# A change to a kernel

A Trainium2 kernel in raw Bass. Each change is traced through the code before it is run; then its result is given, and at the end why.

## The inputs

From the reference program:

~~~python
kernel_name = 'mk_recurrent_d1_jaxref_r4_dee1c3'
_drawn_inputs = setup_inputs
def setup_inputs(seed: int=0):
    np.random.seed(seed)
    _w = jnp.asarray
    def _L0_attn_setup():
        import jax, jax.numpy as jnp
        import numpy as np
        B, S, H = (4, 512, 512)
        key = jax.random.key(seed)
        k1, k2, k3 = jax.random.split(key, 3)
        xav_qkv = float(np.sqrt(6.0 / (H + 3 * H)))
        xav_out = float(np.sqrt(6.0 / (H + H)))
        return {'hidden_states': jax.random.normal(k1, (B, S, H), dtype=jnp.float32), 'w_qkv': jax.random.uniform(k2, (3 * H, H), minval=-xav_qkv, maxval=xav_qkv, dtype=jnp.float32), 'b_qkv': jnp.zeros((3 * H,), dtype=jnp.float32), 'w_out': jax.random.uniform(k3, (H, H), minval=-xav_out, maxval=xav_out, dtype=jnp.float32), 'b_out': jnp.zeros((H,), dtype=jnp.float32)}
    _L0_attn_in = _L0_attn_setup()
    def _L0_ffn_setup():
        import jax, jax.numpy as jnp
        import numpy as np
        TOP_K = 2
        EPS = 1e-06
        key = jax.random.key(seed)
        ks = jax.random.split(key, 5)
        B, S, D, E = (4, 512, 512, 8)
        sd = 1.0 / np.sqrt(D)
        return {'x': jax.random.normal(ks[0], (B, S, D), jnp.float32), 'router_w': jax.random.normal(ks[1], (D, E), jnp.float32) * sd, 'router_b': jnp.zeros((E,), jnp.float32), 'expert_w': jax.random.normal(ks[2], (E, D, D), jnp.float32) * sd, 'expert_b': jnp.zeros((E, D), jnp.float32), 'proj_w': jax.random.normal(ks[3], (D, D), jnp.float32) * sd, 'proj_b': jnp.zeros((D,), jnp.float32), 'norm_w': jnp.ones((D,), jnp.float32)}
    _L0_ffn_in = _L0_ffn_setup()
    _d = {'L0_attn_hidden_states': _L0_attn_in['hidden_states'], 'L0_attn_w_qkv': _L0_attn_in['w_qkv'], 'L0_attn_b_qkv': _L0_attn_in['b_qkv'], 'L0_attn_w_out': _L0_attn_in['w_out'], 'L0_attn_b_out': _L0_attn_in['b_out'], 'L0_ffn_router_w': _L0_ffn_in['router_w'], 'L0_ffn_router_b': _L0_ffn_in['router_b'], 'L0_ffn_expert_w': _L0_ffn_in['expert_w'], 'L0_ffn_expert_b': _L0_ffn_in['expert_b'], 'L0_ffn_proj_w': _L0_ffn_in['proj_w'], 'L0_ffn_proj_b': _L0_ffn_in['proj_b'], 'L0_ffn_norm_w': _L0_ffn_in['norm_w']}
    _x0 = _d['L0_attn_hidden_states']
    _d['L0_attn_hidden_states'] = jax.random.normal(jax.random.fold_in(jax.random.key(seed), 1), (2, 1024, 512), dtype=_x0.dtype)
    del _x0
    return _d
def setup_inputs(seed=0):
    import zlib
    import numpy as np
    out = dict(_drawn_inputs(seed))
    spreads = {'L0_attn_b_qkv': (0.0, 0.1),
     'L0_attn_b_out': (0.0, 0.1),
     'L0_ffn_router_b': (0.0, 0.446),
     'L0_ffn_expert_b': (0.0, 0.8),
     'L0_ffn_proj_b': (0.0, 0.387),
     'L0_ffn_norm_w': (1.0, 0.2)}
    factors = {}
    for name, (base, spread) in spreads.items():
        noise = np.random.default_rng([zlib.crc32(name.encode()), seed]).standard_normal(out[name].shape)
        drawn = base * np.exp(spread * noise) if base else spread * noise
        out[name] = jnp.asarray(drawn.astype(out[name].dtype))
    for name, factor in factors.items():
        out[name] = (out[name] * factor).astype(out[name].dtype)
    return out
~~~

## The kernel

This version passes the check below. Parts that the changes do not touch are left out, as marked.

~~~python
from contextlib import ExitStack
import concourse.bass as bass
from concourse import mybir
P = 128
F32 = mybir.dt.float32
F32R = mybir.dt.float32r
I32 = mybir.dt.int32
ALU = mybir.AluOpType
ACT = mybir.ActivationFunctionType
AX = mybir.AxisListType
ds = bass.ds
LN_EPS = 1e-5
RMS_EPS = 1e-6
RSQRT_SEED = float(0x5F3759DF)
class Chain:
    def __init__(self, eng, sem):
        self.eng, self.sem, self.base, self.k, self.total = eng, sem, 0, 0, 0
# ... lines 18 to 21 left out
    def enter(self, turn, steps):
        self.total = self.base + self.k
        self.base, self.k, self.steps = self.total + turn * steps, 0, steps
    def leave(self, turns):
        assert self.k == self.steps, (self.k, self.steps)
        self.base, self.k = self.total + turns * self.steps, 0
def gated_attention_moe(nc, x, w_qkv, b_qkv, w_out_t, b_out, router_w, router_b,
                        expert_w, expert_b, proj_w, proj_b, norm_w, out):
    B, S, D = x.shape
    E = router_w.shape[1]
    T = B * S
    KC = D // P
    G = T // P
    GB = S // P
    QB = 4
    NB = GB // QB
    NP = E + 2
    SLOT_TILES = 2 * T // P + E
    R, RY = 4, 8
    SPLITS = (0, 1, 2, E - 1, 3, 4, 5, 6, E)
    EARLY = 4
    SCALE = float(D) ** -0.5
    assert D == KC * P == 512 and GB % QB == 0 and SLOT_TILES % 2 == 0
    x_v = x.rearrange("b (t p) h -> b p t h", p=P)
    x_g = x.rearrange("b (t p) h -> (b t) p h", p=P)
    out_g = out.rearrange("b (t p) h -> (b t) p h", p=P)
    wqkv_v = w_qkv.rearrange("(w c p) h -> w p c h", w=3, p=P)
    wout_v = w_out_t.rearrange("(c p) n -> p c n", p=P)
# ... lines 50 to 52 left out
    s_d = nc.dram_tensor("s_scratch", (T, D), F32).ap()
# ... lines 54 to 56 left out
    s_g = s_d.rearrange("(g p) h -> g p h", p=P)
    y_g = y_d.rearrange("(g p) h -> g p h", p=P)
    with ExitStack() as ctx:
        def sb(name, shape, dt=F32, stack=ctx):
            return stack.enter_context(nc.sbuf_tensor(name, shape, dt))
        def sem(name):
            return ctx.enter_context(nc.semaphore(name))
        def sems(name, n):
            return [sem(f"{name}{i}") for i in range(n)]
        ident = sb("ident", [P, P])
        ones = sb("ones", [P, P])
# ... lines 68 to 73 left out
        bcols = sb("bcols", [P, 3, KC])
        tb = sb("tb", [P, KC])
        stats = sb("stats", [P, GB, 6])
# ... lines 77 to 80 left out
        rw = sb("rw", [P, KC, NP])
        rw_hl = sb("rw_hl", [P, KC, 2, NP], F32R)
        rb_bc = sb("rb_bc", [P, NP])
        sbias = sb("sbias", [P, D])
# ... lines 85 to 97 left out
        xb = sb("xb", [P, GB, D])
        wraw = xb[:, :, :].rearrange("p (a c) n -> p a c n", a=2)
        xn = sb("xn", [P, 2, D])
        with ExitStack() as a:
# ... lines 102 to 114 left out
            prob = sb("prob", [P, S], F32, a)
            so = sb("so", [P, 2, D], F32, a)
        with ExitStack() as a:
            raw = [sb(f"raw_{n}", [P, KC, D], F32, a) for n in ("q", "k", "v", "o")]
        with ExitStack() as a:
            sb("raw_qk", [P, 2, KC, D], F32, a)
            xb1 = sb("xb1", [P, GB, D], F32, a)
        xbs = (xb, xb1)
        assert B == 2 and GB == 2 * KC
        with ExitStack() as a:
            W = sb("W", [P, E, 2, KC, D], F32R, a)
            bias_e = sb("bias_e", [P, E, D], F32, a)
# ... lines 127 to 130 left out
        with ExitStack() as a:
            xf = sb("xf", [P, G - R, D], F32, a)
            sf = sb("sf", [P, G - R, D], F32, a)
            yy = sb("yy", [P, G, D], F32, a)
            y1 = sb("y1", [P, RY, D], F32, a)
            y2 = sb("y2", [P, RY, D], F32, a)
            comb = sb("comb", [P, R, D], F32, a)
# ... lines 138 to 143 left out
        x_at = lambda g: xb[:, g, :] if g < R else xf[:, g - R, :]
        s_at = lambda g: xb[:, R + g, :] if g < R else sf[:, g - R, :]
        rows = (xn[:, 0, :], xn[:, 1, :], xg[:, 0, :], xg[:, 1, :])
# ... lines 147 to 152 stand in the diff
            starts = sb("starts", [P, 2, 2 * E], F32, a)
            slots = sb("slots", [P, SLOT_TILES, E], F32, a)
# ... lines 155 to 162 stand in the diff
        fold = sem("fold")
        fold_h = sem("fold_h")
# ... lines 165 to 170 stand in the diff
        xn_st = sems("xn_st", 2)
        t_done = sem("t_done")
# ... lines 173 to 182 left out
        ab_read = sem("ab_read")
        s_done = sem("s_done")
# ... lines 185 to 189 left out
        so_st = sems("so_st", 2)
# ... lines 191 to 197 left out
        we_in = sems("we_in", 2)
        wr_in = sems("wr_in", 2)
# ... lines 200 to 203 left out
        be_in = sem("be_in")
        ix_in = sem("ix_in")
        xg_in = sems("xg_in", 4)
# ... lines 207 to 210 left out
        y_st = sems("y_st", 2)
        fin_x = sems("fin_x", G // R)
        fin_s = sems("fin_s", G // R)
# ... lines 214 to 216 left out
        y_in = sems("y_in", RY)
        y1_done = sem("y1_done")
        c_done = sem("c_done")
# ... lines 220 to 223 left out
        sq_d = sem("sq_d")
        z_done = sem("z_done")
# ... lines 226 to 238 stand in the diff
            return (we_in[k % 2], 16 * (k // 2 + 1)) if k < BY_POOL else (wr_in[k % 2], 16 * ((k - BY_POOL) // 2 + 1))
        def load_raw(eng, k):
            e = SPLITS[k]
            eng.dma_start(wraw[:, k % 2, :, :], expert_v[e] if e < E else proj_v).then_inc(raw_in(k)[0], 16)
        def halves(m):
            k, c = EARLY + m // 2, slice(m % 2 * KC // 2, (m % 2 + 1) * KC // 2)
# ... lines 245 to 247 left out
        def rsqrt(eng, link, r, v, t):
            link(eng.tensor_scalar(r.bitcast(I32), v.bitcast(I32), -0.5, RSQRT_SEED, ALU.mult, ALU.add))
            for _ in range(3):
                link(eng.tensor_tensor(t, r, r, ALU.mult))
                link(eng.tensor_tensor(t, t, v, ALU.mult))
                link(eng.tensor_scalar(t, t, -0.5, 1.5, ALU.mult, ALU.add))
                link(eng.tensor_tensor(r, r, t, ALU.mult))
        @block.sync
# ... lines 256 to 268 stand in the diff
                    .then_inc(x_in[h], 16)
            for b in range(B):
                with sp.Fori(0, GB // 2) as i:
                    for h in range(2):
# ... lines 273 to 283 stand in the diff
                    .then_inc(y_st[h], 16)
            for i in range(PEEL):
# ... lines 286 to 298 stand in the diff
                .then_inc(vec2_in, 16)
            for n in range(1, G // R):
                w, at = slice(R * n, R * n + R), slice(R * n - R, R * n)
                if n > 1:
                    sp.wait_ge(c_done, R * (n - 1))
                sp.dma_start(xf[:, at, :], x_all[:, w, :]).then_inc(fin_x[n], 16)
# ... lines 305 to 311 stand in the diff
                sp.wait_ge(xn_st[q], 8 * G)
                sp.wait_ge(y_st[q], 8 * SLOT_TILES)
        @block.gpsimd
        def _(pool):
            link = Chain(pool, pl)
            pool.memset(ones[:, :], 1.0).then_inc(const, 1)
            link(pool.memset(ident[:, :], 0.0))
            pool.affine_select(out=ident[:, :], in_=ident[:, :], compare_op=ALU.not_equal, fill=1.0,
                               base=0, pattern=[[-1, P]], channel_multiplier=1).then_inc(const, 1)
            pool.wait_ge(const, 1)
            pool.affine_select(out=tri[:, :], in_=ones[:, :], compare_op=ALU.is_gt, fill=0.0,
                               base=0, pattern=[[1, P]], channel_multiplier=-1).then_inc(const, 1)
            pool.iota(rank8[:, :, :], [[0, G], [-1, E]], base=E, channel_multiplier=0,
                      allow_small_or_imprecise_dtypes=True).then_inc(const, 1)
            pool.iota(thr[:, :, :], [[0, E], [P, G]], base=0, channel_multiplier=0,
                      allow_small_or_imprecise_dtypes=True).then_inc(const, 1)
            pool.iota(slot_i[:, :, :], [[1, SLOT_TILES], [0, E]], base=0, channel_multiplier=0,
                      allow_small_or_imprecise_dtypes=True).then_inc(const, 1)
# ... lines 330 to 342 stand in the diff
            pool.wait_ge(routed, 1)
            pool.wait_ge(zero_out, 16)
# ... lines 345 to 348 left out
            def early_low(k):
                e = SPLITS[k]
                pool.wait_ge(e_hi, k + 1)
                pool.tensor_tensor(W[:, e, 1, :, :], wraw[:, k % 2, :, :], W[:, e, 0, :, :], ALU.subtract)\
# ... lines 353 to 362 stand in the diff
                pool.indirect_dma_start(rows[q], None, xn_d,
                                        bass.IndirectOffsetOnAxis(idx[:, q:q + 1], 0)).then_inc(xg_in[q], 16)
            for q in range(2):
                pool.wait_ge(xn_st[q], 8 * G)
# ... lines 367 to 376 stand in the diff
            with pool.Fori(0, SLOT_TILES // 4 - 1) as i:
                link.enter(i, 4)
# ... lines 379 to 381 left out
            link.leave(SLOT_TILES // 4 - 1)
            for q in range(2):
                pool.wait_ge(y_st[q], 8 * SLOT_TILES)
            def gather_y(g, q):
                for n, y in enumerate((y1, y2)):
                    pool.indirect_dma_start(y[:, q, :], None, y_d,
# ... lines 388 to 418 stand in the diff
                nc.scalar.copy(dst, sc[:, (n % 4) // 2, n % 2, :]).then_inc(fold_h, 1)
            for n in range(KC):
                fold_high(n)
            for b in range(B):
                def hi(g, t, h):
                    act.wait_ge(t_done, g + 1)
                    nc.scalar.copy(st_h[:, h, :, :], tp[:, h, :, :]).then_inc(hi_done, 1)
                    act.wait_ge(hi_done, g + 1)
                    nc.scalar.copy(xt_h[:, :, ds(t * P, P)], st_h[:, h, :, :]).then_inc(xh_done, 1)
                def v_hi(g, t, h):
                    act.wait_ge(ab_full, 24 * b + t + 1)
                    nc.scalar.copy(v_h[:, ds(t, 1), :].rearrange("p a n -> p (a n)"), ab[:, h, :]).then_inc(ab_hi, 1)
# ... lines 431 to 433 left out
                with act.Fori(0, GB // 2 - 1) as i:
                    for h in range(2):
                        v_hi(g0 + 2 * i + h, 2 * i + h, h)
# ... lines 437 to 448 stand in the diff
                    act.wait_ge(*raw_in(k))
                    nc.scalar.copy(W[:, e, 0, :, :], wraw[:, k % 2, :, :]).then_inc(e_hi, 1)
                def attention_block(i, route_here=False, tail=False):
                    for c in range(KC):
                        act.wait_ge(ab_full, 24 * b + 8 + 8 * i + c + 1)
                        nc.scalar.activation(t_h[:, c, :], ab[:, c % 2, :], ACT.Identity, bias=tb[:, c:c + 1])\
                            .then_inc(ab_hi, 1)
                    def pt_split(j):
                        act.wait_ge(ptr_done, 1 + g0 + QB * i + j + 1)
                        nc.scalar.copy(pt_h[:, j % 2, :, :], tp[:, :, :, :].rearrange("p a c n -> p (a c) n"))\
                            .then_inc(pt_hi, 1)
                    for j in range(QB):
# ... lines 461 to 464 left out
                        act.wait_ge(mx, g0 + QB * i + j + 1)
                        act.wait_ge(ptr_done, g0 + QB * i + j + 1)
# ... lines 467 to 480 left out
            def g_split(i, h):
                act.wait_ge(g_t, i + 1)
                nc.scalar.copy(st_h[:, h, :, :], tp[:, h, :, :]).then_inc(g_hi, 1)
            def silu(i, h):
                act.wait_ge(ab_read, 2 + 24 * B + i + 1)
                nc.scalar.activation(yt[:, h, :], yt[:, h, :], ACT.Silu).then_inc(silu_d, 1)
            def w_high(m):
                k, whole, high, _ = halves(m)
                act.wait_ge(*raw_in(k))
                nc.scalar.copy(high, whole).then_inc(w_hi, 1)
            def load_next(k):
                act.wait_ge(w_lo, 2 * (k - 1 - EARLY))
                load_raw(act, k)
            act.wait_ge(s_done, G)
# ... lines 495 to 498 left out
            act.wait_ge(ab_full, 24 * B)
# ... lines 500 to 518 left out
            def normalise(g):
                act.wait_ge(fin_x[g // R], 16)
                nc.scalar.activation(yy[:, g, :], x_at(g), ACT.Identity, bias=shift[:, g:g + 1],
                                     scale=rstd[:, g:g + 1]).then_inc(xn_back, 1)
            def c_split(g):
                act.wait_ge(c_t, g + 1)
                nc.scalar.copy(st_h[:, g % 2, :, :], tp[:, g % 2, :, :]).then_inc(c_hi, 1)
            def squares(g):
                act.wait_ge(ab_read, 2 + 24 * B + SLOT_TILES + g + 1)
# ... lines 528 to 534 stand in the diff
            act.wait_ge(vec2_in, 32)
            nc.scalar.copy(pb_h[:, :], pb[:, :]).then_inc(pb_hi, 1)
# ... lines 537 to 541 left out
        def _(dve):
            link = Chain(dve, dv)
# ... lines 544 to 562 stand in the diff
                ve, vo = stats[:, :, 2], stats[:, :, 5]
                m, r = mean[:, g0:g0 + GB], rstd[:, g0:g0 + GB]
# ... lines 565 to 567 left out
                link(vec.tensor_tensor(v, ve, vo, ALU.add))
                link(vec.tensor_scalar(a, a, 0.25, LN_EPS, ALU.mult, ALU.add))
                link(vec.scalar_tensor_tensor(v, v, 1.0 / D, a, ALU.mult, ALU.add))
                link(vec.tensor_tensor(m, me, mo, ALU.add))
# ... lines 572 to 574 left out
            def normalise(b, t, h, first=False):
                g = GB * b + t
                if not first:
                    dve.wait_ge(t_done, g - 1)
                    dve.wait_ge(xn_st[h], 8 * (g - h))
                vec.tensor_scalar(xn[:, h, :], xbs[b][:, ds(t, 1), :].rearrange("p a n -> p (a n)"),
                                  mean[:, ds(g, 1)], rstd[:, ds(g, 1)], ALU.subtract, ALU.mult).then_inc(xn_ready, 1)
            def lo(b, t, h):
# ... lines 583 to 586 left out
                vec.tensor_copy(xt_l[:, :, ds(t * P, P)], st_l[:, h, :, :]).then_inc(xl_done, 1)
            def read_logits(b):
# ... lines 589 to 591 left out
                link(vec.tensor_reduce(L, two.rearrange("p (t a n) -> p t n a", t=GB, a=2), AX.X, ALU.add))
                link(vec.tensor_tensor(L, L, rb_bc[:, :].unsqueeze(1).to_broadcast([P, GB, NP]), ALU.add))
                dve.sem_inc(lg_read, 1)
            def v_lo(b, t, h):
                dve.wait_ge(ab_hi, 16 * b + t + 1)
                vec.tensor_tensor(v_l[:, ds(t, 1), :].rearrange("p a n -> p (a n)"), ab[:, h, :],
                                  v_h[:, ds(t, 1), :].rearrange("p a n -> p (a n)"), ALU.subtract).then_inc(ab_read, 1)
            def fold_low(n):
                dve.wait_ge(fold_h, n + 1)
# ... lines 601 to 615 stand in the diff
                wide = lambda n: route[:, n, :, :]
                per_token = lambda v: v.unsqueeze(2).to_broadcast([P, G, E])
                def best(values, top, last, onehot):
# ... lines 619 to 621 left out
                    link(vec.tensor_reduce(last, wide(0), AX.X, ALU.max))
                    link(vec.tensor_tensor(onehot, rank8[:, :, :], per_token(last), ALU.is_equal))
                best(L, row(0), row(1), wide(1))
                link(vec.scalar_tensor_tensor(wide(2), wide(1), -3e38, L, ALU.mult, ALU.add))
                best(wide(2), row(2), row(1), wide(3))
                vec.tensor_tensor(wide(4), wide(1), wide(3), ALU.add).then_inc(a_done, 1)
# ... lines 628 to 652 left out
                n_tiles, first = small[:, 8, 0:E], small[:, 11, 0:E]
# ... lines 654 to 671 left out
                for onehot, pos in ((wide(1), pos1), (wide(3), pos2)):
                    link(vec.tensor_tensor(wide(8), wide(7), onehot, ALU.mult))
                    link(vec.tensor_reduce(row(1), wide(8), AX.X, ALU.add))
                    link(vec.tensor_copy(pos[:, :], row(1)))
                    at, cell = row(2).bitcast(I32), (cell1 if pos is pos1 else cell2)
                    link(vec.tensor_scalar(at, pos[:, :], P - 1, None, ALU.bitwise_and))
                    link(vec.tensor_scalar(cell[:, :], pos[:, :], P.bit_length() - 1, None, ALU.logical_shift_right))
                    link(vec.scalar_tensor_tensor(cell[:, :], at, float(SLOT_TILES), cell[:, :], ALU.mult, ALU.add))
# ... lines 680 to 685 left out
            batch_stats(0)
            normalise(0, 0, 0, True)
# ... lines 688 to 694 stand in the diff
                with dve.Fori(0, GB // 2 - 1) as i:
                    for h in range(2):
# ... lines 697 to 702 left out
                    v_lo(b, GB - 2 + h, h)
                if b + 1 < B:
# ... lines 705 to 710 stand in the diff
                    normalise(b + 1, 1, 1)
                    fold_low(KC + 3)
                    read_logits(b)
                def attention_block(i, routing=None, tail=False):
# ... lines 715 to 717 left out
                    for c in range(KC):
                        dve.wait_ge(ab_hi, 16 * b + 8 + KC * i + c + 1)
                        vec.scalar_tensor_tensor(t_l[:, c, :], ab[:, c % 2, :], tb[:, c:c + 1], t_h[:, c, :],
                                                 ALU.add, ALU.subtract).then_inc(ab_read, 1)
# ... lines 722 to 724 left out
                    def row_max(j):
                        n = g0 + QB * i + j
                        key = logits[:, ds(n, 1), E:E + 1].rearrange("p a n -> p (a n)")
                        dve.wait_ge(s_done, n + 1)
# ... lines 729 to 732 left out
                    def pt_low(j):
                        dve.wait_ge(pt_hi, g0 + QB * i + j + 1)
                        vec.tensor_tensor(pt_l[:, j % 2, :, :], tp[:, :, :, :].rearrange("p a c n -> p (a c) n"),
                                          pt_h[:, j % 2, :, :], ALU.subtract).then_inc(pt_lo, 1)
                    def attn_out(j):
                        dve.wait_ge(ab_full, 24 * b + 8 + 8 * i + 4 + j + 1)
                        link(vec.reciprocal(small[:, 4 + j, 3:4], small[:, 4 + j, 2:3]))
                        dve.wait_ge(so_st[j % 2], 8 * g0 + 32 * i + 16 * (j // 2) + 16)
                        vec.scalar_tensor_tensor(so[:, j % 2, :], ab[:, j % 2, :], small[:, 4 + j, 3:4], sbias[:, :],
                                                 ALU.mult, ALU.add).then_inc(ab_read, 1)
# ... lines 743 to 776 left out
            def add_bias(i, h, first=False):
                e = dve.value_load(texp[0:1, ds(i, 1)], min_val=0, max_val=E - 1)
                dve.wait_ge(ab_full, 24 * B + i + 1)
                if not first:
                    dve.wait_ge(y_st[h], 8 * (i - h))
                vec.tensor_tensor(yt[:, h, :], ab[:, h, :], bias_e[:, ds(e, 1), :].rearrange("p a n -> p (a n)"),
                                  ALU.add).then_inc(ab_read, 1)
            g_low(0, 0)
            for i in range(PEEL):
                g_low(i + 1, (i + 1) % 2)
                if i == 0:
                    for q in range(2):
                        dve.wait_ge(so_st[q], 16 + 8 * G)
                    dve.wait_ge(be_in, 16)
# ... lines 791 to 800 left out
            def combine(g):
                q = g % RY
                dve.wait_ge(y1_done, g + 1)
                vec.scalar_tensor_tensor(comb[:, g % R, :], y2[:, q, :], w2[:, g:g + 1], y1[:, q, :],
                                         ALU.mult, ALU.add).then_inc(c_done, 1)
# ... lines 806 to 809 left out
            def add_product(g):
                dve.wait_ge(xn_back, g + 1)
                dve.wait_ge(ab_full, 24 * B + SLOT_TILES + g + 1)
                vec.tensor_tensor(yy[:, g, :], ab[:, g % 2, :], yy[:, g, :], ALU.add).then_inc(ab_read, 1)
            def weigh(g):
                dve.wait_ge(sq_d, g + 1)
                vec.tensor_tensor(yy[:, g, :], yy[:, g, :], nrm_bc[:, :], ALU.mult).then_inc(z_done, 1)
            def times_s(g):
# ... lines 818 to 823 stand in the diff
            for step in range(-1, G + LAG):
                for lag, do in ((-1, combine), (0, c_low), (1, add_product), (LAG, times_s), (2, weigh)):
# ... lines 826 to 828 left out
        def _(pe):
# ... lines 830 to 833 left out
            def transpose_tile(src, h):
                for c in range(KC):
# ... lines 836 to 862 stand in the diff
                    pe.wait_ge(xn_ready, g + 1)
                    if not first:
                        pe.wait_ge(lo_done, g - 1)
                    transpose_tile(xn[:, h, :], h).then_inc(t_done, 1)
                def tile_product(g, t, h):
                    pe.wait_ge(lo_done, g + 1)
                    pe.wait_ge(ab_read, 24 * b + t + 1)
                    for c in range(KC):
                        last = product(ab[:, h, :], st_h[:, h, c, :], st_l[:, h, c, :],
                                       nw_h[:, c, :], nw_l[:, c, :], c == 0, c == KC - 1)
# ... lines 873 to 881 stand in the diff
                with pe.Fori(1, GB // 2 - 1) as i:
                    for h in range(2):
                        turn(g0 + 2 * i + h + 1, 1 - h)
                        tile_product(g0 + 2 * i + h, 2 * i + h, h)
# ... lines 886 to 892 stand in the diff
                for m in range(2):
                    keys = slice(m * 512, (m + 1) * 512)
                    logits_t = tp[:, m, :, :].rearrange("p c n -> p (c n)")
                    for c in range(KC):
                        both = rw_hl[:, c, :, :].rearrange("p a n -> p (a n)")
                        last = nc.tensor.matmul(logits_t[0:2 * NP, :], both, xt_h[:, c, keys], start=(c == 0),
# ... lines 899 to 905 left out
                last.then_inc(rt_done, 1)
                def turn_logits():
                    pe.wait_ge(lt_out, b + 1)
                    for t in range(GB):
                        last = nc.tensor.transpose(tp[:, 0, :, :].rearrange("p c n -> p (c n)")[:, 2 * NP * t:2 * NP * (t + 1)],
# ... lines 911 to 917 stand in the diff
                    pe.wait_ge(a_done, 1)
                    chosen = route[:, 4, :, :].rearrange("p g e -> p (g e)")
                    for m, w in enumerate((tri, ones)):
# ... lines 921 to 927 stand in the diff
                        a = g0 + QB * i + j
                        pe.wait_ge(exp_done, a + 1)
                        for c in range(KC):
                            if j == 0:
                                pe.wait_ge(ab_read, use + 2 + c + 1)
                            for m in range(2):
                                last = product(sc[:, j % 2, m, :], t_h[:, c, j * P:(j + 1) * P],
# ... lines 935 to 937 left out
                        last.then_inc(s_done, 1)
                    def turn_probs(j):
                        a = g0 + QB * i + j
                        pe.wait_ge(exp_done, a + 3)
                        pe.wait_ge(pt_lo, a + 1)
                        transpose_tile(prob[:, 0:KC * P], 0)
                        transpose_tile(prob[:, KC * P:2 * KC * P], 1).then_inc(ptr_done, 1)
                    def attend(j):
                        a = g0 + QB * i + j
                        pe.wait_ge(pt_lo, a + 2)
                        pe.wait_ge(ab_read, use + KC + j + 1)
                        for c in range(GB):
                            last = product(ab[:, j % 2, :], pt_h[:, j % 2, c, :], pt_l[:, j % 2, c, :],
                                           v_h[:, c, :], v_l[:, c, :], c == 0, c == GB - 1)
                        last.then_inc(ab_full, 1)
                    for n in range(KC):
                        pe.wait_ge(ab_read, use + n + 1)
                        for c in range(KC):
                            w = slice(n * P, (n + 1) * P)
                            q = ds(i * (QB * P), QB * P)
                            last = product(ab[:, n % 2, :], mw_h[:, c, w], mw_l[:, c, w], xt_h[:, c, q], xt_l[:, c, q],
                                           c == 0, c == KC - 1)
                        last.then_inc(ab_full, 1)
# ... lines 961 to 991 left out
            def expert(i, h):
                e = pe.value_load(texp[0:1, ds(i, 1)], min_val=0, max_val=E - 1)
                pe.wait_ge(g_lo, i + 1)
                pe.wait_ge(ab_read, 24 * B + i + 1)
                for c in range(KC):
                    rh = W[:, ds(e, 1), 0, c, :].rearrange("p a n -> p (a n)")
                    rl = W[:, ds(e, 1), 1, c, :].rearrange("p a n -> p (a n)")
                    last = product(ab[:, h, :], st_h[:, h, c, :], st_l[:, h, c, :], rh, rl, c == 0, c == KC - 1)
                last.then_inc(ab_full, 1)
# ... lines 1001 to 1003 left out
            for i in range(PEEL):
                turn_rows(i + 1, (i + 1) % 4, (i + 1) // 4, i == 0)
                if i == 0:
                    pe.wait_ge(e_lo, EARLY)
                elif i in SPLITS[EARLY:]:
                    pe.wait_ge(w_lo, 2 * (SPLITS.index(i) + 1 - EARLY))
# ... lines 1010 to 1018 left out
            def turn_comb(g):
                pe.wait_ge(c_done, g + 1)
# ... lines 1021 to 1023 left out
            def project(g):
# ... lines 1025 to 1029 left out
                for c in range(KC):
                    last = product(ab[:, h, :], st_h[:, h, c, :], st_l[:, h, c, :],
# ... lines 1032 to 1042 left out
def kernel(**inputs):
# ... lines 1044 to 1048 left out
    D = x.shape[-1]
# ... lines 1050 to 1070 left out
~~~

## The check

Each version is built for the chip and then run in the instruction-level simulator with its race detector on. The run must end, and the outputs must be finite and agree with the reference within bounds. A version can fail by a data race, a semaphore race, a deadlock, NaN or inf, wrong values, a read of memory that it has not written, or a refusal by the build. The simulator fills memory that was never written with NaN and refuses most reads of bytes that still belong to an earlier tile.

## Change 1, to the kernel above

~~~diff
--- before.py
+++ after.py
@@ -147,6 +147,7 @@
         bvb = prob[:, 0:KC * P].rearrange("p (c n) -> p c n", c=KC)
         bo_bc = so[:, 0, :]
         prod = so[:, 1, 0:KC]
+        bias_rows = prob[0:1, 0:2 * D]
         with ExitStack() as a:
             route = sb("route", [P, 10, G, E], F32, a)
             padded = sb("padded", [P, 2, 2 * G, E], F32, a)
@@ -155,8 +156,10 @@
         sc = ctx.enter_context(nc.psum_tensor("sc", [P, 2, 2, 512], F32))
         tp = ctx.enter_context(nc.psum_tensor("tp", [P, 2, KC, P], F32))
         ab = ctx.enter_context(nc.psum_tensor("ab", [P, 2, D], F32))
-        w_in = sems("w_in", 4)
+        vo_in = sems("vo_in", KC)
+        qk_in = sems("qk_in", 2)
         vec_in = sem("vec_in")
+        rw_in = sem("rw_in")
         x_in = sems("x_in", 2)
         const = sem("const")
         zero_out = sem("zero_out")
@@ -165,6 +168,7 @@
         fold_l = sem("fold_l")
         pre = sem("pre")
         vecs = sem("vecs")
+        rows_out = sem("rows_out")
         pre_done = sem("pre_done")
         dv = sem("dv")
         xn_ready = sem("xn_ready")
@@ -226,13 +230,15 @@
         r_done = sem("r_done")
         g_done = sem("g_done")
         m_done = sem("m_done")
-        o_done = sem("o_done")
+        o_done = sems("o_done", 2)
         o_st = sem("o_st")
         cnt_read = sem("cnt_read")
         block = ctx.enter_context(nc.Block())
         BY_POOL = 6
         LATE = 2 * (len(SPLITS) - EARLY)
         AHEAD = 4
+        RMS = ((0, 4), (4, 8), (8, 12), (12, 14), (14, 16))
+        assert G == 16
         LAG = 8
         PEEL = E
         def raw_in(k):
@@ -256,13 +262,14 @@
         def _(sp):
             sp.sem_inc(so_st[0], 16)
             sp.sem_inc(so_st[1], 16)
-            for n in (2, 3):
-                sp.dma_start(raw[n][:, :, :], wqkv_v[n] if n < 3 else wout_v).then_inc(w_in[n], 16)
+            for c in range(KC):
+                sp.dma_start(raw[2][:, c, :], wqkv_v[2][:, c, :]).then_inc(vo_in[c], 16)
+                sp.dma_start(raw[3][:, c, :], wout_v[:, c, :]).then_inc(vo_in[c], 16)
             for h in range(2):
                 sp.dma_start(xb[:, h * GB // 2:(h + 1) * GB // 2, :], x_v[0][:, h * GB // 2:(h + 1) * GB // 2, :])\
                     .then_inc(x_in[h], 16)
             for n in (0, 1):
-                sp.dma_start(raw[n][:, :, :], wqkv_v[n]).then_inc(w_in[n], 16)
+                sp.dma_start(raw[n][:, :, :], wqkv_v[n]).then_inc(qk_in[n], 16)
             sp.wait_ge(vecs, 1)
             for h in range(2):
                 sp.dma_start(xb1[:, h * GB // 2:(h + 1) * GB // 2, :], x_v[1][:, h * GB // 2:(h + 1) * GB // 2, :])\
@@ -273,11 +280,20 @@
                         sp.wait_ge(xn_ready, GB * b + 2 * i + h + 1)
                         sp.dma_start(xn_g[ds(GB * b + 2 * i + h, 1), :, :].rearrange("a p n -> p (a n)"),
                                      xn[:, h, :]).then_inc(xn_st[h], 16)
-                with sp.Fori(0, NB) as i:
+                def store_out(i, j):
+                    sp.wait_ge(ab_read, 2 + 24 * b + 8 + 8 * i + 4 + j + 1)
+                    sp.dma_start(s_g[ds(GB * b + QB * i + j, 1), :, :].rearrange("a p n -> p (a n)"),
+                                 so[:, j % 2, :]).then_inc(so_st[j % 2], 16)
+                with sp.Fori(0, NB if b + 1 < B else NB - 1) as i:
                     for j in range(QB):
-                        sp.wait_ge(ab_read, 2 + 24 * b + 8 + 8 * i + 4 + j + 1)
-                        sp.dma_start(s_g[ds(GB * b + QB * i + j, 1), :, :].rearrange("a p n -> p (a n)"),
-                                     so[:, j % 2, :]).then_inc(so_st[j % 2], 16)
+                        store_out(i, j)
+            for j in range(QB):
+                if j == 1:
+                    sp.wait_ge(s_done, G)
+                    sp.dma_start(bias_e[:, :, :].rearrange("p e f -> p (e f)"),
+                                 expert_b.rearrange("e f -> (e f)").rearrange("(a n) -> a n", a=1)
+                                 .to_broadcast([P, E * D])).then_inc(be_in, 16)
+                store_out(NB - 1, j)
             def store_y(i, h):
                 sp.wait_ge(silu_d, i + 1)
                 sp.dma_start(y_g[ds(i, 1), :, :].rearrange("a p n -> p (a n)"), yt[:, h, :])\
@@ -286,13 +302,13 @@
                 store_y(i, i % 2)
             x_all, s_all = (v.rearrange("g p n -> p g n") for v in (x_g, s_g))
             sp.wait_ge(w_lo, LATE)
-            for q in range(2):
-                sp.wait_ge(so_st[q], 16 + 8 * G)
             sp.dma_start(xb[:, 0:R, :], x_all[:, 0:R, :]).then_inc(fin_x[0], 16)
-            sp.dma_start(xb[:, R:2 * R, :], s_all[:, 0:R, :]).then_inc(fin_s[0], 16)
             with sp.Fori(PEEL // 2, SLOT_TILES // 2) as i:
                 for h in range(2):
                     store_y(2 * i + h, h)
+            for q in range(2):
+                sp.wait_ge(so_st[q], 16 + 8 * G)
+            sp.dma_start(xb[:, R:2 * R, :], s_all[:, 0:R, :]).then_inc(fin_s[0], 16)
             sp.wait_ge(ab_full, 24 * B + SLOT_TILES)
             sp.dma_start(pb[:, :], proj_b.rearrange("(a n) -> a n", a=1)).then_inc(vec2_in, 16)
             sp.dma_start(nrm_bc[:, :], norm_w.rearrange("(a n) -> a n", a=1).to_broadcast([P, D]))\
@@ -305,7 +321,7 @@
                 sp.wait_ge(c_done, R * (n - 1) + 2)
                 sp.dma_start(sf[:, at, :], s_all[:, w, :]).then_inc(fin_s[n], 16)
             for g in range(G):
-                sp.wait_ge(o_done, g + 1)
+                sp.wait_ge(o_done[g % 2], g // 2 + 1)
                 sp.dma_start(out_g[g], yy[:, g, :]).then_inc(o_st, 16)
             sp.wait_ge(o_st, 16 * G)
             for q in range(2):
@@ -330,13 +346,11 @@
             pool.iota(ids[:, :], [[P, G]], base=0, channel_multiplier=1).then_inc(const, 1)
             link(pool.memset(zeros[:, :], 0))
             pool.dma_start(tab_d.rearrange("(p i) a -> p (i a)", p=P), zeros[:, :]).then_inc(zero_out, 16)
-            pool.dma_start(bcols[:, :, :], b_qkv).then_inc(vec_in, 16)
-            pool.dma_start(bo_bc, b_out.rearrange("(a n) -> a n", a=1).to_broadcast([P, D])).then_inc(vec_in, 16)
             link(pool.memset(rw[:, :, :], 0.0))
             link(pool.memset(rb_bc[:, :], 0.0))
-            pool.dma_start(rw[:, :, 0:E], router_w.rearrange("(c p) e -> p c e", p=P)).then_inc(vec_in, 16)
+            pool.dma_start(rw[:, :, 0:E], router_w.rearrange("(c p) e -> p c e", p=P)).then_inc(rw_in, 16)
             pool.dma_start(rb_bc[:, 0:E], router_b.rearrange("(a n) -> a n", a=1).to_broadcast([P, E]))\
-                .then_inc(vec_in, 16)
+                .then_inc(rw_in, 16)
             pool.wait_ge(xn_ready, GB)
             for k in range(2):
                 load_raw(pool, k)
@@ -353,10 +367,11 @@
                     .then_inc(e_lo, 1)
                 pool.wait_ge(e_lo, k + 1)
                 load_raw(pool, k + 2)
-            for k in range(EARLY):
+            for k in range(2):
                 early_low(k)
             pool.wait_ge(scat, 32 * G)
             pool.dma_start(token[:, :], tab_d.rearrange("(p i) a -> p (i a)", p=P)).then_inc(ix_in, 16)
+            early_low(2)
             def gather(i, q):
                 link(pool.tensor_copy(idx[:, q:q + 1], token[:, ds(i, 1)]))
                 pool.nop(nofuse=True)
@@ -367,10 +382,7 @@
             pool.wait_ge(ix_in, 16)
             gather(0, 0)
             gather(1, 1)
-            pool.wait_ge(s_done, G)
-            pool.dma_start(bias_e[:, :, :].rearrange("p e f -> p (e f)"),
-                           expert_b.rearrange("e f -> (e f)").rearrange("(a n) -> a n", a=1)
-                           .to_broadcast([P, E * D])).then_inc(be_in, 16)
+            early_low(3)
             pool.wait_ge(ptr_done, 1 + G)
             gather(2, 2)
             gather(3, 3)
@@ -388,31 +400,30 @@
                                             bass.IndirectOffsetOnAxis((pos1, pos2)[n][:, g:g + 1], 0))\
                         .then_inc(y_in[q], 16)
             def inverse_rms(n):
-                w = slice(R * n, R * n + R)
-                pool.wait_ge(sq_d, R * n + R)
+                w = slice(*RMS[n])
+                pool.wait_ge(sq_d, w.stop)
                 link(pool.tensor_scalar(small[:, 1, w], small[:, 0, w], 1.0 / D, RMS_EPS, ALU.mult, ALU.add))
                 rsqrt(pool, link, small[:, 2, w], small[:, 1, w], small[:, 3, w])
                 pool.sem_inc(r_done, 1)
             def add_x(g):
                 pool.wait_ge(m_done, g + 1)
-                pool.tensor_tensor(yy[:, g, :], yy[:, g, :], x_at(g), ALU.add).then_inc(o_done, 1)
+                pool.tensor_tensor(yy[:, g, :], yy[:, g, :], x_at(g), ALU.add).then_inc(o_done[g % 2], 1)
             for g in range(G):
                 if g >= RY:
                     pool.wait_ge(c_done, g - RY + 1)
                 gather_y(g, g % RY)
                 if g == RY + R + 1:
                     inverse_rms(0)
-            for n in range(1, G // R):
-                for q in range(2):
-                    add_x(R * (n - 1) + q)
-                inverse_rms(n)
-                for q in range(2, R):
-                    add_x(R * (n - 1) + q)
-            for q in range(R):
-                add_x(G - R + q)
+            for g in range(G - 1):
+                for n in range(1, len(RMS)):
+                    if g == RMS[n][0] - 2:
+                        inverse_rms(n)
+                add_x(g)
         @block.scalar
         def _(act):
             act.sem_inc(exp_done, 2)
+            act.dma_start(bcols[:, :, :], b_qkv).then_inc(vec_in, 16)
+            act.dma_start(bo_bc, b_out.rearrange("(a n) -> a n", a=1).to_broadcast([P, D])).then_inc(vec_in, 16)
             def fold_high(n):
                 act.wait_ge(fold, n + 1)
                 dst = (nw_h if n < KC else mw_h)[:, n % KC, :]
@@ -437,12 +448,14 @@
                         hi(g0 + 2 * i + h + 2, 2 * i + h + 2, h)
                 for h in range(2):
                     v_hi(g0 + GB - 2 + h, GB - 2 + h, h)
+                if b == 0:
+                    act.wait_ge(vecs, 2)
+                    nc.scalar.copy(bias_rows, ab[0:1, :, :].rearrange("p a n -> p (a n)")).then_inc(rows_out, 1)
+                    for n in range(KC, 2 * KC):
+                        fold_high(n)
                 act.wait_ge(rt_done, b + 1)
                 nc.scalar.copy(prob[0:2 * NP, :], tp[0:2 * NP, :, :, :].rearrange("p a c n -> p (a c n)"))\
                     .then_inc(lt_out, 1)
-                if b == 0:
-                    for n in range(KC, 2 * KC):
-                        fold_high(n)
                 def early_high(k):
                     e = SPLITS[k]
                     act.wait_ge(routed, 1)
@@ -528,7 +541,7 @@
                 nc.scalar.activation(sq[:, g % 2, :], yy[:, g, :], ACT.Square,
                                      accum_out=small[:, 0, g:g + 1]).then_inc(sq_d, 1)
             def gate(g):
-                act.wait_ge(r_done, g // R + 1)
+                act.wait_ge(r_done, 1 + [a <= g < b for a, b in RMS].index(True))
                 act.wait_ge(z_done, g + 1)
                 nc.scalar.activation(yy[:, g, :], yy[:, g, :], ACT.Silu, scale=small[:, 2, g:g + 1])\
                     .then_inc(g_done, 1)
@@ -544,19 +557,17 @@
             vec = nc.vector
             dve.sem_inc(ab_read, 2)
             dve.sem_inc(pt_lo, 1)
-            dve.wait_ge(vec_in, 64)
-            dve.wait_ge(const, 7)
+            dve.wait_ge(vec_in, 32)
+            dve.wait_ge(const, 1)
             vec.tensor_tensor(prod, bcols[:, 0, :], bcols[:, 1, :], ALU.mult).then_inc(pre, 1)
             for c in range(KC):
                 vec.tensor_scalar(bvb[:, c, :], ones[:, :], bcols[:, 2, c:c + 1], None, ALU.mult).then_inc(pre, 1)
             def row_stats(b):
-                for h in range(2):
-                    dve.wait_ge(x_in[h], 16 * (b + 1))
-                    with dve.Fori(0, GB // 2) as t:
-                        link.enter(t, 1)
-                        link(vec.bn_stats(stats[:, ds(t + h * (GB // 2), 1), :].rearrange("p a s -> p (a s)"),
-                                          xbs[b][:, ds(t + h * (GB // 2), 1), :].rearrange("p a n -> p (a n)")))
-                    link.leave(GB // 2)
+                for t in range(GB):
+                    if t % (GB // 2) == 0:
+                        dve.wait_ge(x_in[t // (GB // 2)], 16 * (b + 1))
+                    last = vec.bn_stats(stats[:, t, :], xbs[b][:, t, :])
+                link(last)
             def batch_stats(b):
                 g0 = GB * b
                 me, mo = stats[:, :, 1], stats[:, :, 4]
@@ -601,15 +612,19 @@
                 h, l = (nw_h, nw_l) if n < KC else (mw_h, mw_l)
                 vec.tensor_tensor(l[:, n % KC, :], sc[:, (n % 4) // 2, n % 2, :], h[:, n % KC, :], ALU.subtract)\
                     .then_inc(fold_l, 1)
+            def fold_value_bias():
+                dve.wait_ge(vecs, 1)
+                vec.tensor_tensor(sbias[:, :], ab[:, 1, :], bo_bc, ALU.add).then_inc(pre_done, 1)
             def fold_biases():
-                dve.wait_ge(vecs, 1)
+                dve.wait_ge(rw_in, 32)
+                dve.wait_ge(const, 7)
+                dve.wait_ge(vecs, 3)
                 vec.tensor_copy(tb[:, :], ab[:, 0, 0:KC]).then_inc(pre_done, 1)
                 link(vec.tensor_copy(rw[:, :, E], ab[:, 0, KC:2 * KC]))
                 vec.tensor_reduce(rb_bc[:, E:E + 1], ab[:, 0, 2 * KC:3 * KC], AX.X, ALU.add).then_inc(pre_done, 1)
-                link(vec.tensor_tensor(sbias[:, :], ab[:, 1, :], bo_bc, ALU.add))
                 link(vec.tensor_copy(rw_hl[:, :, 0, :], rw[:, :, :]))
                 vec.tensor_tensor(rw_hl[:, :, 1, :], rw[:, :, :], rw_hl[:, :, 0, :], ALU.subtract).then_inc(pre_done, 1)
-                dve.wait_ge(pre_done, 3)
+                dve.wait_ge(pre_done, 4)
             def choose():
                 L = logits[:, :, 0:E]
                 row = lambda n: small[:, n, :]
@@ -688,7 +703,7 @@
             normalise(0, 1, 1, True)
             for n in range(KC):
                 fold_low(n)
-            fold_biases()
+            fold_value_bias()
             for b in range(B):
                 g0 = GB * b
                 lo(b, 0, 0)
@@ -705,6 +720,7 @@
                     row_stats(b + 1)
                     fold_low(KC)
                     fold_low(KC + 1)
+                    fold_biases()
                     batch_stats(b + 1)
                     fold_low(KC + 2)
                     normalise(b + 1, 0, 0)
@@ -818,6 +834,9 @@
                 dve.wait_ge(fin_s[g // R], 16)
                 dve.wait_ge(g_done, g + 1)
                 vec.tensor_tensor(yy[:, g, :], yy[:, g, :], s_at(g), ALU.mult).then_inc(m_done, 1)
+                if g == G - 1:
+                    dve.wait_ge(m_done, G)
+                    vec.tensor_tensor(yy[:, g, :], yy[:, g, :], x_at(g), ALU.add).then_inc(o_done[g % 2], 1)
             dve.wait_ge(pb_hi, 1)
             vec.tensor_tensor(pb_l[:, :], pb[:, :], pb_h[:, :], ALU.subtract).then_inc(pb_lo, 1)
             vec.tensor_copy(one_row[:, :], ones[0:1, :]).then_inc(pb_lo, 1)
@@ -836,27 +855,28 @@
                     last = nc.tensor.transpose(tp[:, h, c, :], src[:, c * P:(c + 1) * P], ident[:, :])
                 return last
             pe.sem_inc(ptr_done, 1)
-            def fold_weights(first, left, right):
-                for n in range(first, first + KC):
-                    for c in range(KC):
-                        last = nc.tensor.matmul(sc[:, (n % 4) // 2, n % 2, :], left[:, c, (n % KC) * P:(n % KC + 1) * P],
-                                                right[:, c, :], start=(c == 0), stop=(c == KC - 1))
-                    last.then_inc(fold, 1)
-            for n in (2, 3):
-                pe.wait_ge(w_in[n], 16)
-            fold_weights(0, raw[2], raw[3])
+            for c in range(KC):
+                pe.wait_ge(vo_in[c], 32)
+                for n in range(KC):
+                    last = nc.tensor.matmul(sc[:, n // 2, n % 2, :], raw[2][:, c, n * P:(n + 1) * P], raw[3][:, c, :],
+                                            start=(c == 0), stop=(c == KC - 1))
+                    if c == KC - 1:
+                        last.then_inc(fold, 1)
             pe.wait_ge(pre, 1 + KC)
-            for n in (0, 1):
-                pe.wait_ge(w_in[n], 16)
-            for m, (left, col) in enumerate(((raw[1], 0), (raw[0], 1))):
-                for n in range(KC):
-                    for c in range(KC):
-                        nc.tensor.matmul(ab[:, 0, m * KC + n:m * KC + n + 1], left[:, c, n * P:(n + 1) * P],
-                                         bcols[:, col, c:c + 1], start=(c == 0), stop=(c == KC - 1))
-            nc.tensor.matmul(ab[:, 0, 2 * KC:3 * KC], ones[:, :], prod, start=True, stop=True)
             for c in range(KC):
                 last = nc.tensor.matmul(ab[:, 1, :], bvb[:, c, :], raw[3][:, c, :], start=(c == 0), stop=(c == KC - 1))
             last.then_inc(vecs, 1)
+            def bias_products():
+                for m, right in enumerate((raw[1], raw[0])):
+                    for c in range(KC):
+                        last = nc.tensor.matmul(ab[0:1, m, :], bcols[:, m, c:c + 1], right[:, c, :],
+                                                start=(c == 0), stop=(c == KC - 1))
+                last.then_inc(vecs, 1)
+            def turn_biases():
+                pe.wait_ge(rows_out, 1)
+                for n in range(2 * KC):
+                    nc.tensor.transpose(ab[:, 0, n:n + 1], bias_rows[:, n * P:(n + 1) * P], ident[0:1, 0:1])
+                nc.tensor.matmul(ab[:, 0, 2 * KC:3 * KC], ones[:, :], prod, start=True, stop=True).then_inc(vecs, 1)
             for b in range(B):
                 g0 = GB * b
                 def turn(g, h, first=False):
@@ -873,9 +893,12 @@
                     last.then_inc(ab_full, 1)
                 if b:
                     pe.wait_ge(pt_lo, 1 + g0)
+                else:
+                    pe.wait_ge(const, 7)
                 turn(g0, 0, b == 0)
                 if b == 0:
                     pe.wait_ge(fold_l, KC)
+                    pe.wait_ge(pre_done, 1)
                 for h in range(2):
                     turn(g0 + h + 1, 1 - h, b == 0 and h == 0)
                     tile_product(g0 + h, h, h)
@@ -886,7 +909,19 @@
                 turn(g0 + GB - 1, 1)
                 for h in range(2):
                     tile_product(g0 + GB - 2 + h, GB - 2 + h, h)
-                pe.wait_ge(pre_done, 3)
+                pe.wait_ge(ab_read, 2 + 24 * b + GB)
+                if b == 0:
+                    for n in range(2):
+                        pe.wait_ge(qk_in[n], 16)
+                    bias_products()
+                    for n in range(KC):
+                        for c in range(KC):
+                            last = nc.tensor.matmul(sc[:, n // 2, n % 2, :], raw[0][:, c, n * P:(n + 1) * P],
+                                                    raw[1][:, c, :], start=(c == 0), stop=(c == KC - 1))
+                        last.then_inc(fold, 1)
+                        if n == 1:
+                            turn_biases()
+                    pe.wait_ge(pre_done, 4)
                 pe.wait_ge(lo_done, g0 + GB)
                 pe.wait_ge(xh_done, g0 + GB)
                 pe.wait_ge(xl_done, g0 + GB)
@@ -911,7 +946,6 @@
                                                    prob[0:2 * NP, t * P:(t + 1) * P], ident[0:2 * NP, 0:2 * NP])
                     last.then_inc(lt_back, 1)
                 if b == 0:
-                    fold_weights(KC, raw[0], raw[1])
                     turn_logits()
                     pe.wait_ge(fold_l, 2 * KC)
                 def count_chosen():
@@ -921,7 +955,6 @@
                         dst = tp[:, m, :, :].rearrange("p c n -> p (c n)")[:, 0:G * E]
                         last = nc.tensor.matmul(dst, w[:, :], chosen, start=True, stop=True)
                     last.then_inc(cnt, 1)
-                pe.wait_ge(ab_read, 2 + 24 * b + GB)
                 def attention_block(i, route_here=False):
                     use = 24 * b + 8 + 8 * i
                     def scores(j):
~~~

### Trace

1. The hunks, in order.
   - `bias_rows = prob[0:1, 0:2 * D]` is a new alias.
   - `w_in` becomes `vo_in[4]` and `qk_in[2]`; `rw_in` and `rows_out` are new; `o_done` is split in two; `RMS` gives five groups.
   - Sync loads raw v/o by chunk, raw q/k on `qk_in`, peels the last `store_out` group, takes over the `bias_e` load, and moves the `fin_s[0]` load after the `y` stores.
   - Gpsimd drops the `bcols`/`bo_bc` loads and the `bias_e` load, and spreads `early_low` and `inverse_rms`.
   - Scalar loads `bcols`/`bo_bc`, copies `bias_rows`, and runs its folds earlier.
   - Vector splits the bias folding, unrolls `bn_stats`, and adds the last x itself.
   - TensorE makes the v/o fold chunk-outer, uses row-form bias products plus transposes, and moves the q/k fold earlier within b=0.

2. V/O fold. Loop c outer, n inner, into `sc[:, n // 2, n % 2, :]`, four full 2 KiB banks. Does interleaving four groups clear another's bits? The Trainium skill's PSUM page limits `first_mm` clearing to the bank written, and each n has its own bank. `vo_in[c]` gets two DMAs of 16 and the wait is 32, the full total. Closed.

3. `bvb` and `bo_bc`. `bcols`/`bo_bc` give `vec_in` 32, and the wait is 32. `bvb` needs `ones`: `const` at 1. But `const` has increments from several gpsimd instructions: ones (1), ident, tri, iotas. Could another increment meet `const >= 1` first? `ones` is issued first; the ident memset is linked; the ident `affine_select` follows `link`, whose body is left out. The wait `pool.wait_ge(const, 1)` of the old code accepts the same ambiguity: ident's `affine_select` could meet 1 only if it completed before `ones`' memset. Each Q7 core takes its instructions in order, and an instruction completes when all cores are done, so a later one cannot complete first. That is the very wait the passing code has on gpsimd. Closed.

4. `bo_bc` lies in `so[:, 0, :]`, `bvb` in `prob[:, 0:512]`, `prod` in `so[:, 1, 0:4]`. `fold_value_bias` reads `ab[:, 1, :]` and `bo_bc` after `vecs` 1. The first `so` write is `attn_out`, on Vector after it, behind further waits. `bias_rows` overwrites `prob[0, 0:1024]` while `bvb` sits in `prob[:, 0:512]`: is `bvb` read before that? The bvb matmuls complete before `vecs` 1; the copy waits `vecs >= 2`. Ordered.
   Does `prob` alias the raw weights? The region at `with ExitStack() as a` is reused: `prob` and `so` sit at the end of the attention stack, while `raw` restarts at the same base. The raw four take 4·4·512·4 = 32 KiB, and `xb1` starts after 16 KiB of `raw_qk`, running 16 KiB: it overlays raw v/o. Old code already kept `bvb` in `prob` live with `raw`, so `prob` lies past 32 KiB, at least for columns 0:512 on all partitions; columns 512:1024 follow upward, towards `so`. No raw overlap.

5. `xb1` overlays raw[2], raw[3]. Sync waits `vecs >= 1` before loading x_v[1]. `vecs` 1 comes from the last bvb matmul, after every read of raw[2] and raw[3], since matmuls complete in order. `vecs` now reaches 3, but 1 is met first by that. Closed. raw[0], raw[1] lie in `raw_qk`, read later; what else writes those 16 KiB? The attention tensors in lines 102 to 114 share the stack. `xt_h`, `v_h` and the like, if placed there, would be written during b=0's tile loop. The old `fold_weights(KC, raw[0], raw[1])` ran after the b=0 tile loop and `turn_logits`, so raw[0] and raw[1] already lived through that loop. The new reads end earlier. Closed.

6. Bias products: `ab[0:1, m, :]`, lhsT `bcols[:, m, c:c+1]`, K=128, M=1, rhs `raw[1][:, c, :]`. The old form gave `ab[:, 0, m*KC+n]` = raw[1] block n transposed times `bcols[:, 0]`. The new row m=0 is bcols_q · raw[1]; element n*128+p matches. m=1 uses raw[0] with column 1; matches. `bias_products` needs both `ab` banks free: `pe.wait_ge(ab_read, 2 + GB)` = 10 covers eight `v_lo` reads. `sbias` read bank 1: `pre_done >= 1` was awaited before the first `tile_product`. Good.

7. Transposes: `nc.tensor.transpose(ab[:, 0, n:n+1], bias_rows[:, n*128..], ident[0:1, 0:1])`: input [1,128], output [128,1], fp32, eight columns. `rows_out` waits for Scalar to finish reading `ab`. Each writes its own columns; `start` clearing bits loses no data. The `ones`×`prod` matmul writes columns 8 to 11. Then `vecs` is 3. Vector reads `ab[:, 0, 0:4]`, `4:8`, `8:12`; old mapping is identical. `rows_out` 1 follows `vecs` 2, incremented once on the `bias_products` end.
   Is `prod` intact? It is in `so[:, 1, 0:4]`, unwritten until `attn_out`.

8. Deadlock through the q/k fold. TensorE fold n=0,1 are issued, then `turn_biases` waits `rows_out`. Scalar: after `v_hi` for the last two, waits `vecs` 2, copies, then `fold_high(4..7)`. So `rows_out` needs only `vecs` 2. `sc` was last read by `fold_low(0..3)`: `fold_l >= 4` was awaited before. Vector: `v_lo`, then `row_stats(1)` (x_in 32), `fold_low(4)`, `fold_low(5)`, `fold_biases` (vecs 3). `fold_h` 5 and 6 come from Scalar on `fold` 5 and 6, both issued before `turn_biases`. TensorE then does n=2,3, then waits `pre_done` 4. Vector's four: sbias 1, tb 2, rb_bc 3, rw_hl 4. Scalar's `rt_done` wait follows its folds, which need only `fold` 8. No cycle.

9. `mw_h` written earlier than before: do `mw_h` or `mw_l` overlay raw? `fold_high(4)` now runs while TensorE reads raw[0]/raw[1] for n=2,3. Old `fold_weights(KC)` with `fold_high` also overlapped the later matmuls with the earlier copies. Closed.
   `fold_h` order and `prob`: `lt_out` copy writes `prob[0:20, :]` after `bias_rows`; the transposes read it. Scalar's `lt_out` copy waits `rt_done` 1, from TensorE logits after `turn_biases`. Ordered.

10. `rw`, `rb_bc`: `rw_in` 32 and `const` 7 before use; TensorE now waits `const` 7 before the first transpose. Complete.

11. `row_stats`: eight `bn_stats` with only the last linked. Do later reads wait for all eight? Vector is strict FIFO and the link fires on the last completing; writes are disjoint. `stats` for b=1 overwrites batch 0's, read by linked ops. `batch_stats(1)` follows. Completion in order on the engine covers the earlier seven.

12. Sync tail: `store_out(NB-1, j)` uses b=1 after the loop: closure `b` is 1. `bias_e` overlay: load after `s_done` G, as on gpsimd. Before it, `store_out(.., 0)` waits `ab_read`; that needs `attend` and Sync's own earlier stores. But `so_st[0]`'s increments continue. `bias_e` then sits behind `W`: what else occupied its bytes is unchanged from the old guard `s_done >= G`; gpsimd's old position also followed gathers with `ix_in`, `scat`, `routed`, and `early_low(3)`, whose `e_hi` waits come from Scalar. Whether the bytes are also covered by `t_h`, `xt_h`, read by scores until `s_done` G, or by `mw`, is fixed by left-out lines; mw and xt reads precede that by TensorE order.
   Scalar's and Vector's own accesses in that overlay, such as `t_l` writes, precede `s_done` through their semaphores.

13. `fin_s[0]` load into `xb[:, R:2R]` waits `w_lo` LATE and all `so_st` counts: 16+128 each. s stores are complete. `wraw` overlays `xb`; covered. The first `x` load there too. Does `fin_s` late block anything? `fin_s` is needed by `times_s`, after all experts.

14. RMS: groups end 4, 8, 12, 14, 16. `inverse_rms(1)` at g=2, needs `sq_d` 8; (2) at g=6 needs 12; (3) at g=10 needs 14; (4) at g=12 needs 16. `squares` runs ahead of `times_s`: at Vector step s, `times_s(s-8)`, `weigh(s-2)`, `add_product(s-1)`. With gpsimd stalled for group 1 at `sq_d` 8, Vector reaches `add_product(7)` at step 8, needing `times_s(0)`, gated by group 0. Group 4 needs `add_product(15)` at step 16; before it `times_s(7)` needs group 1. `inverse_rms(4)` follows `add_x(11)`, `m_done` 12, step 19; group 2 is made after `add_x(5)`. `times_s(12)` needs group 3, made after `add_x(9)`. `times_s(14)` needs group 4, after `add_x(11)`. No cycle.

15. Last add: Vector waits `m_done` G, adds, increments `o_done[1]`. Gpsimd increments `o_done[1]` for g=1..13, seven; Sync waits 8 for g=15. Could Vector's increment arrive before gpsimd's g=13 and meet the wait for 7? Sync at g=13 waits `o_done[1] >= 7`. If gpsimd has finished 1,3,..,11 (6) and Vector has added g=15, the count is 7 and yy[:, 13] may be unfinished. Is there an order? Vector's g=15 waits `m_done` 16 and `g_done` 16; the latter needs `r_done` 5, which follows only `add_x(11)`. `add_x(12)` and `add_x(13)` come after `inverse_rms(4)` on gpsimd, and nothing on Vector waits for them. So `o_done[1] >= 7` can be met by either engine's increment.

16. Weighing it. The increments from two engines on `o_done[1]` are unordered, and Sync's wait for 7 can be met by the wrong one, letting the store of tile 13 overtake `add_x(13)`. The detector works on order rather than timing, so the semaphore itself is reported. Everything else traced closed, the left-out overlay of `bias_e` apart. The forecast is a semaphore race.

Verdict before the run: it fails with a semaphore race (chance of passing: 15 in 100).

### Result

The version failed with a semaphore race.

~~~text
SemaphoreRace: SP (I-67) increments semaphore 108:x_in0 from 16 to 32 and is not ordered after DVE (I-1396)'s wait for it >= 16, which can be met by SP (I-62) (incremented it to 16) and also by this update: on hardware the wait may pass after either.
~~~

## Trying a fix

Sync's `xb1` load raises `x_in[0]` from 16 to 32. Vector's wait for 16 in `row_stats(0)` should count only the `xb` load, but nothing orders the second increment after that wait or after the first load's increments. The gate is `vecs >= 1`. Before the change, TensorE signalled it after both q/k loads, queued behind the x loads. Now it needs only `vo_in`, queued ahead of them, and `pre`, signalled before `row_stats(0)`. The repair can restore order after the counted increments; Sync waiting for `x_in[h] >= 16` does so for both halves without waiting for q/k. The same slip stands in step 15: Vector's `o_done[1]` increment can meet Sync's wait for 7. Giving Vector's last tile its own semaphore separates the producers.

~~~diff
--- before.py
+++ after.py
@@ -273,4 +273,5 @@
             sp.wait_ge(vecs, 1)
             for h in range(2):
+                sp.wait_ge(x_in[h], 16)
                 sp.dma_start(xb1[:, h * GB // 2:(h + 1) * GB // 2, :], x_v[1][:, h * GB // 2:(h + 1) * GB // 2, :])\
                     .then_inc(x_in[h], 16)
@@ -322,5 +323,5 @@
                 sp.dma_start(sf[:, at, :], s_all[:, w, :]).then_inc(fin_s[n], 16)
             for g in range(G):
-                sp.wait_ge(o_done[g % 2], g // 2 + 1)
+                sp.wait_ge(o_done[g // (G - 1)], g % (G - 1) + 1)
                 sp.dma_start(out_g[g], yy[:, g, :]).then_inc(o_st, 16)
             sp.wait_ge(o_st, 16 * G)
@@ -408,5 +409,5 @@
             def add_x(g):
                 pool.wait_ge(m_done, g + 1)
-                pool.tensor_tensor(yy[:, g, :], yy[:, g, :], x_at(g), ALU.add).then_inc(o_done[g % 2], 1)
+                pool.tensor_tensor(yy[:, g, :], yy[:, g, :], x_at(g), ALU.add).then_inc(o_done[0], 1)
             for g in range(G):
                 if g >= RY:
@@ -837,5 +838,5 @@
                 if g == G - 1:
                     dve.wait_ge(m_done, G)
-                    vec.tensor_tensor(yy[:, g, :], yy[:, g, :], x_at(g), ALU.add).then_inc(o_done[g % 2], 1)
+                    vec.tensor_tensor(yy[:, g, :], yy[:, g, :], x_at(g), ALU.add).then_inc(o_done[1], 1)
             dve.wait_ge(pb_hi, 1)
             vec.tensor_tensor(pb_l[:, :], pb[:, :], pb_h[:, :], ALU.subtract).then_inc(pb_lo, 1)
~~~

Each `xb1` increment now follows all 16 increments of its `xb` half, and the load waited for is already issued, so no cycle arises. GpSimd raises `o_done[0]` for tiles 0 to 14, meeting waits 1 to 15; Vector alone raises `o_done[1]` to 1 for tile 15. No semaphore is added. The remaining risk is a hidden fault, chiefly the left-out overlays under `bias_e` or another order that the old q/k waits supplied. Chance of passing: 77 in 100.

The patched version passed the check.

The pass confirms that the `x_in` report is gone; the patched version was not run on a chip. It cures that fault. The `o_done` hunks also separate the producers, but no run tested them alone or reported that race. Given up are any overlap of each `xb1` half with its own `xb` half and the parity split of `o_done`; Vector's own last add stays. No further place shows in the printed lines.

## Why change 1 failed

The deciding rule: an increment that a `>=` wait does not count is safe when it is ordered after the wait, or after the increments that the wait counted. One semaphore serves the loads of both batches here, so the release of the second load has to carry one of these orders.

Sync's `sp.wait_ge(vecs, 1)` and the `xb1` load on `x_in[h]` behind it stood in the passing kernel too. TensorE's waits for `w_in[0]` and `w_in[1]` then came before `vecs`. The Trainium skill's DMA page says that a completion increment is a strongly ordered write, which lands after every earlier write from that SDMA engine. That this carried the order over the earlier x loads is likely; the message does not say. Change 1 moved the q/k wait (`qk_in`) past `vecs` 1.

A chip could be harmed (not run): the same page reports stale reads when two DMAs in flight share a semaphore, because early engine increments of the later one fill the count.

The trace in hindsight. The outcome was reached by a wrong cause: step 15 found `o_done[1]`, while the message names `x_in0`. Step 15's race stands on the code (six GpSimd increments plus Vector's make 7), but no run shows it.

Step 16 is false in "Everything else traced closed": `x_in` was open. Its "the semaphore itself is reported" is false too; the report is on `x_in0`. Step 5 tested the `vecs` wait only for the `raw` bytes, and step 8 passed `x_in` 32 without asking about the wait for 16.

Two more statements are false, though the verdict does not hang on them. Step 5 says that the old `fold_weights(KC, raw[0], raw[1])` ran after `turn_logits`; the old code calls `turn_logits()` after it. Step 14 says that `add_product(7)` at step 8 needs `times_s(0)`; Vector's tuple puts `add_product` before `times_s` in each step.

Steps 4, 5, 9 and 12 lean on left-out allocations. The patched version leaves those lines alone and passes the check, which bears out their conclusions there but not each argument.

To carry over. When a change moves a wait to after a signal that releases a second DMA onto a reused semaphore, check that the signal still implies that the first DMA has landed or that its waiter has passed.
